# A change to a kernel

A Trainium2 kernel in raw Bass. Each change is traced through the code before it is run; then its result is given, and at the end why.

## The inputs

The reference program's inputs, by name, type and shape:

~~~text
x: float32 [8, 128, 256]
ctx_2048: float32 [8, 128, 256]
mask_1xSxS2_ff0: float32 [1, 128, 128]
L0_xattn_Wq: float32 [256, 2048]
L0_xattn_bq: float32 [2048]
L0_xattn_Wk: float32 [256, 512]
L0_xattn_bk: float32 [512]
L0_xattn_Wv: float32 [256, 512]
L0_xattn_bv: float32 [512]
L0_xattn_Wo: float32 [2048, 256]
L0_xattn_qn_w: float32 [128]
L0_xattn_kn_w: float32 [128]
L0_ffn_gate_weight: float32 [32, 256]
L0_ffn_gate_up_proj: float32 [32, 192, 256]
L0_ffn_down_proj: float32 [32, 256, 96]
L1_xattn_wq: float32 [256, 256]
L1_xattn_bq: float32 [256]
L1_xattn_wkv: float32 [512, 256]
L1_xattn_bkv: float32 [512]
L1_xattn_wp: float32 [256, 256]
L1_xattn_bp: float32 [256]
L1_ffn_gate_w: float32 [1024, 256]
L1_ffn_gate_b: float32 [1024]
L1_ffn_val_w: float32 [1024, 256]
L1_ffn_val_b: float32 [1024]
L1_ffn_out_w: float32 [256, 1024]
L1_ffn_out_b: float32 [256]
~~~

## The kernel

This version passes the check below. Parts that the changes do not touch are left out, as marked.

~~~python
from contextlib import ExitStack
import concourse.bass as bass
from concourse import mybir
P = 128
BANK = 512
F32 = mybir.dt.float32
F32R = mybir.dt.float32r
BF16 = mybir.dt.bfloat16
ALU = mybir.AluOpType
ACT = mybir.ActivationFunctionType
AX_X = mybir.AxisListType.X
B, S, D = 8, 128, 256
T = B * S
KC = D // P
# ... lines 15 to 19 left out
NH1 = 16
HD1 = D // NH1
HC = P // HD1
HIDDEN = 4 * D
RND = 12582912.0
# ... lines 25 to 28 left out
BQ, BP, BG, BV, BO = (slice(a, a + n) for a, n in (
    (0, D), (D, D), (2 * D, HIDDEN), (2 * D + HIDDEN, HIDDEN), (2 * D + 2 * HIDDEN, D)))
LAST_PHASE = 4
class Mem:
# ... lines 33 to 35 left out
    def sb(self, name, shape, dt=F32):
        return self.ctx.enter_context(self.nc.sbuf_tensor(name, shape, dt))
    def sem(self, name):
# ... lines 39 to 48 left out
def constants_and_first_norm(nc, io, k):
    with ExitStack() as ctx:
# ... lines 51 to 54 left out
        rstd = m.sb("a_rstd", [P, B])
        vpe = m.sb("a_vpe", [P, B])
        xn = m.sb("a_xn", [P, B, D])
# ... lines 58 to 65 left out
        def _(sp):
# ... lines 67 to 70 left out
        def _(pool):
# ... lines 72 to 90 left out
        def _(dve):
# ... lines 92 to 102 left out
        def _(pe):
# ... lines 104 to 110 left out
        def _(act):
# ... lines 112 to 118 left out
def layer0_attention(nc, io, k):
    with ExitStack() as ctx:
        m = Mem(nc, ctx)
        ps_s, ps_q, ps_kv, ps_pt, ps_qt, ps_kt, ps_o, ps_y = banks(k)
# ... lines 123 to 141 left out
        ahead = ("qkv_ready", "pt_ready", "ol_ready", "scores_read", "y_added", "exp_done", "sq_done", "qt_ready",
# ... lines 143 to 150 left out
        def done(eng, name, n):
            eng.wait_ge(s[name], n + (2 if name in ahead else 1))
# ... lines 153 to 157 left out
        def stage(b, g, lag, work):
            b, g = (b, g - lag) if g >= lag else (b - 1, g - lag + NKV0)
            if type(b) is not int or 0 <= b < B:
                work(b, g, b * NKV0 + g)
        def program(eng, step, before=None, split=None):
# ... lines 163 to 181 left out
        def _(sp):
# ... lines 183 to 187 left out
        def _(pe):
# ... lines 189 to 202 left out
            def attend(b, g, n):
# ... lines 204 to 259 left out
        def _(dve):
# ... lines 261 to 277 left out
            def invert_sums(b, g, n):
                done(dve, "exp_done", n)
                freed(dve, "probn_done", n)
                nc.vector.reciprocal(rinv[:, :], rsum[:, :]).then_inc(s["rinv_done"], 1)
# ... lines 282 to 294 left out
            def add_bias(b, g, n):
                done(dve, "proj_done", n)
                if type(b) is not int or n >= 2:
                    freed(dve, "q_turned", n - 1)
                    freed(dve, "kn_done", n - 1)
                    freed(dve, "v_ready", n - 1)
                bias = k.bias_a[:, g * 6 * P:(g + 1) * 6 * P]
                nc.vector.tensor_tensor(qkv[:, g % 2, 0:4 * P], ps_q[:, :], bias[:, 0:4 * P], ALU.add)
                nc.vector.tensor_tensor(qkv[:, g % 2, 4 * P:6 * P], ps_kv[:, 0:2 * P], bias[:, 4 * P:6 * P],
                                        ALU.add).then_inc(s["qkv_ready"], 1)
# ... lines 305 to 329 left out
        def _(act):
# ... lines 331 to 336 left out
            def exps(b, g, n):
                done(act, "nmax_done", n)
                freed(act, "probn_done", n)
                for r in range(GH):
                    last = nc.scalar.activation(prob[:, r * P:(r + 1) * P], sc[:, r * P:(r + 1) * P], ACT.Exp,
                                                bias=nmax[:, r:r + 1], accum_out=rsum[:, r:r + 1])
# ... lines 343 to 377 left out
        def _(pool):
            def inverse_norms(b, g, n):
# ... lines 380 to 385 left out
                nc.gpsimd.tensor_tensor(kn[:, :], qkv[:, g % 2, 4 * P:5 * P], rnorm[:, g, 4:5].broadcast_to([P, P]),
                                        ALU.mult).then_inc(s["kn_done"], 1)
            def normed_probs(b, g, n):
                done(pool, "rinv_done", n)
                freed(pool, "p_turned", n)
                nc.gpsimd.tensor_tensor(probn[:, :].rearrange("p (r e) -> p r e", r=GH),
                                        prob[:, :].rearrange("p (r e) -> p r e", r=GH),
                                        rinv[:, :].rearrange("p (r o) -> p r o", o=1).broadcast_to([P, GH, P]),
                                        ALU.mult).then_inc(s["probn_done"], 1)
# ... lines 395 to 397 left out
            def split(g):
                pool.wait_ge(out_hi, g + 1)
                nc.gpsimd.tensor_tensor(k.wa_lo[:, g, OUT], k.wa_raw[:, g % WA_SLOTS, OUT],
                                        k.wa_hi[:, g, OUT].bitcast(F32), ALU.subtract).then_inc(out_lo, 1)
            start_ahead(pool, "probn_done", "kn_done", "rnorm_done")
            program(pool, step, split=split)
def router_and_layer1_keys(nc, io, k):
    with ExitStack() as ctx:
# ... lines 406 to 410 left out
        amax = m.sb("e_amax", [P, 2 * KC])
        scale = m.sb("e_scale", [P, 2 * KC])
        inv = m.sb("e_inv", [P, 2 * KC])
        rounded = m.sb("e_rounded", [P, 2 * KC, D])
# ... lines 415 to 426 left out
        rstd = m.sb("c_rstd", [P, B])
        xn = m.sb("c_xn", [P, B, D])
# ... lines 429 to 454 left out
        s = {n: m.sem(f"c_{n}") for n in names}
        wf_loaded = [m.sem(f"c_wf_loaded{j}") for j in range(3)]
        k.w_loaded = [m.sem(f"d_w_loaded{j}") for j in range(3)]
        block = ctx.enter_context(nc.Block())
        @block.sync
        def _(sp):
# ... lines 461 to 464 left out
            for j in range(3):
                sp.dma_start(k.raw[:, j, :], io["wm"][j]).then_inc(k.w_loaded[j], 16)
# ... lines 467 to 470 left out
            sp.dma_start(k.bias1[:, :], io["bias1"].partition_broadcast(P)).then_inc(s["small_loaded"], 16)
# ... lines 472 to 476 left out
        def _(pool):
            pool.wait_ge(s["mv"], B)
            nc.gpsimd.tensor_scalar(vpe[:, :], mv[:, :, 1], 1e-5, None, ALU.add).then_inc(s["vpe"], 1)
            pool.wait_ge(s["vpe"], 1)
            nc.gpsimd.tensor_tensor(rstd[:, :], vpe[:, :], k.neg_half[:, 0:B], ALU.pow).then_inc(s["rstd"], 1)
            nc.gpsimd.memset(ones[:, :], 1.0).then_inc(s["ones_set"], 1)
            pool.wait_ge(s["kv_hi"], 1)
            nc.gpsimd.tensor_tensor(ctx_lo[:, :, :], k.ctx_t[:, :, :], ctx_hi[:, :, :].bitcast(F32), ALU.subtract).then_inc(s["kv_lo"], 1)
            pool.wait_ge(s["kv_hi"], 2)
            nc.gpsimd.tensor_tensor(wkv_lo[:, :, :], wkv[:, :, :], wkv_hi[:, :, :].bitcast(F32), ALU.subtract).then_inc(s["kv_lo"], 1)
# ... lines 487 to 492 left out
        def _(dve):
# ... lines 494 to 499 left out
            nc.vector.tensor_reduce(amax[:, :], wqp[:, :, :], AX_X, ALU.max, apply_absolute_value=True).then_inc(s["row_scales"], 1)
            nc.vector.memset(prob[:, :, NE:], -1.0)
            dve.wait_ge(s["gw_hi"], 1)
            nc.vector.tensor_tensor(gw_lo[:, :, :], gw[:, :, :], gw_hi[:, :, :].bitcast(F32), ALU.subtract).then_inc(s["gw_lo"], 1)
            dve.wait_ge(s["row_scales"], 1)
            nc.vector.tensor_scalar(scale[:, :], amax[:, :], 1.0 / 127.0, 1e-8, ALU.mult, ALU.max).then_inc(s["row_scales"], 1)
            dve.wait_ge(s["rstd"], 1)
            for t in range(B):
                nc.vector.tensor_scalar(xn[:, t, :], k.x_res[:, t, :], mv[:, t, 0:1], rstd[:, t:t + 1],
                                        ALU.subtract, ALU.mult).then_inc(s["xn_ready"], 1)
            dve.wait_ge(s["row_scales"], 2)
            nc.vector.reciprocal(inv[:, :], scale[:, :]).then_inc(s["row_scales"], 1)
# ... lines 512 to 514 left out
            for t in range(B):
                dve.wait_ge(s["x_hi"], t + 1)
                x_hi = k.xn_hi[:, :, t * P:(t + 1) * P]
                nc.vector.tensor_tensor(k.xn_lo[:, :, t * P:(t + 1) * P], bank[t][:, 0:D].rearrange("p (c n) -> p c n", c=KC),
                                        x_hi.bitcast(F32), ALU.subtract).then_inc(s["x_lo"], 1)
# ... lines 520 to 531 left out
            nc.vector.tensor_tensor(logit[:, :, :], logits, by_token(nmax[:, :], NE), ALU.add).then_inc(s["probs"], 1)
# ... lines 533 to 559 left out
            nc.vector.tensor_tensor(comb[:, :, :], sel[:, :, :], by_token(tinv[:, 1, :], NE), ALU.mult).then_inc(s["comb_ready"], 1)
# ... lines 561 to 570 left out
        def _(act):
            act.wait_ge(s["gw_loaded"], 16)
            nc.scalar.activation(gw_hi[:, :, :], gw[:, :, :], ACT.Copy).then_inc(s["gw_hi"], 1)
            nc.scalar.activation(ctx_hi[:, :, :], k.ctx_t[:, :, :], ACT.Copy).then_inc(s["kv_hi"], 1)
            act.wait_ge(s["wkv_loaded"], 16)
            nc.scalar.activation(wkv_hi[:, :, :], wkv[:, :, :], ACT.Copy).then_inc(s["kv_hi"], 1)
            for t in range(B):
                act.wait_ge(s["x_turned"], t + 1)
                nc.scalar.activation(k.xn_hi[:, :, t * P:(t + 1) * P], bank[t][:, 0:D].rearrange("p (c n) -> p c n", c=KC),
                                     ACT.Copy).then_inc(s["x_hi"], 1)
            act.wait_ge(s["logits_t"], 2)
            nc.scalar.activation(logit_t[:, T // 2:], ps_logit_t[1][0:NE, :], ACT.Copy).then_inc(s["logits_t_kept"], 1)
            act.wait_ge(k.w_loaded[0], 16)
            nc.scalar.activation(k.w_hi[:, 0, :], k.raw[:, 0, :], ACT.Copy).then_inc(s["w_hi"], 1)
# ... lines 585 to 591 left out
            for n in range(4):
                c, half = n // 2, n % 2
                act.wait_ge(s["side_made"], n + 1)
                nc.scalar.activation(k.k1_t[:, c, half * 512:(half + 1) * 512], side[n % 3][:, :], ACT.Identity,
                                     bias=bk[:, c:c + 1]).then_inc(s["side_kept"], 1)
            for n in range(4, 8):
                act.wait_ge(s["side_made"], n + 1)
                nc.scalar.activation(k.v1[:, 2 * (n - 4):2 * (n - 3), :], side[n % 3][:, :].rearrange("p (b d) -> p b d", b=2),
                                     ACT.Copy).then_inc(s["side_kept"], 1)
            act.wait_ge(s["comb_turned"], 1)
            nc.scalar.activation(comb_t[:, T // 2:], ps_comb[1][0:NE, :], ACT.Copy).then_inc(s["comb_kept"], 1)
            for n in range(8, 10):
                act.wait_ge(s["side_made"], n + 1)
                nc.scalar.activation(k.wqp_t[:, n - 8, :, :], side[n % 3][:, :].rearrange("p (c n) -> p c n", c=KC),
                                     ACT.Copy, bias=-RND).then_inc(s["side_kept"], 1)
            act.wait_ge(s["side_made"], 11)
            nc.scalar.activation(k.scale_qp[:, :], side[10 % 3][:, :], ACT.Copy).then_inc(s["side_kept"], 1)
# ... lines 609 to 611 left out
        def _(pe):
# ... lines 613 to 636 left out
            for n in range(4):
                c, half = n // 2, n % 2
                ps = side_free(n)
# ... lines 640 to 646 left out
            for n in range(4, 8):
                ps = side_free(n)
# ... lines 649 to 662 left out
            for n in range(8, 10):
                ps = side_free(n)
# ... lines 665 to 669 left out
            ps = side_free(10)
# ... lines 671 to 678 left out
def experts(nc, io, k):
    with ExitStack() as ctx:
# ... lines 681 to 684 left out
        raw, w_hi, w_lo, w_loaded = k.raw, k.w_hi, k.w_lo, k.w_loaded
# ... lines 686 to 692 left out
        ahead = ("gu_done", "h_done", "down_done", "lo_done", "h_lo_done")
        plain = ("gate_up_done", "silu_done", "h_hi_done", "hi_done", "acc_kept", "y_turned", "y_added",
                 "piece_rounded", "piece_clipped")
        s = {n: m.sem(f"d_{n}") for n in ahead + plain}
        weight_loaded = [m.sem(f"d_weight_loaded{j}") for j in range(3)]
# ... lines 698 to 700 left out
        def done(eng, name, n):
            eng.wait_ge(s[name], n + (2 if name in ahead else 1))
# ... lines 703 to 705 left out
        def stage(i, u, lag, work):
            i, u = (i, u - lag) if u >= lag else (i - 1, u - lag + 6)
            if type(i) is not int or 0 <= i < MT // 3:
                work(i, u // 2, u % 2, i * 6 + u)
# ... lines 710 to 725 left out
        def _(sp):
# ... lines 727 to 742 left out
        def _(pe):
# ... lines 744 to 768 left out
            pe.sem_inc(s["down_done"], 1)
            program(pe, step)
            pe.wait_ge(s["acc_kept"], 4)
            for t in range(B):
                if t >= 4:
                    pe.wait_ge(s["y_added"], t - 3)
                ps = (ps_g + ps_u)[t % 4]
# ... lines 776 to 779 left out
        def _(act):
            def hi_part(i, j):
# ... lines 782 to 784 left out
                nc.scalar.activation(w_hi[:, j, :], raw[:, j, :], ACT.Copy).then_inc(s["hi_done"], 1)
# ... lines 786 to 789 left out
            def h_high(i, j, half, n):
                done(act, "h_done", n)
                freed(act, "down_done", n)
                nc.scalar.activation(h_hi[:, half, :], h[:, half, :], ACT.Copy).then_inc(s["h_hi_done"], 1)
            def step(i, u):
# ... lines 795 to 797 left out
                if type(i) is int and i == 0:
                    nc.scalar.activation(piece(k.wf, u), piece(k.wf, u), ACT.Copy, bias=RND, scale=k.ginv[:, u // 2:u // 2 + 1]
# ... lines 800 to 802 left out
            def integers(n):
                act.wait_ge(s["piece_clipped"], n + 1)
                nc.scalar.activation(piece(k.w_ffn, n), piece(k.wf, n), ACT.Copy, bias=-RND)
            act.sem_inc(s["hi_done"], 1)
# ... lines 807 to 809 left out
            for n in (2, 3):
                nc.scalar.activation(y_t[:, n // 2, n % 2 * HALF:(n % 2 + 1) * HALF], acc[n][:, :], ACT.Copy).then_inc(s["acc_kept"], 1)
        @block.vector
        def _(dve):
            def lo_part(i, j):
                dve.wait_ge(s["hi_done"], i * 3 + (j + 1))
                nc.vector.tensor_tensor(w_lo[:, j, :], raw[:, j, :], w_hi[:, j, :].bitcast(F32),
                                        ALU.subtract).then_inc(s["lo_done"], 1)
            def gate_times_up(i, j, half, n):
                done(dve, "silu_done", n)
                freed(dve, "h_done", n)
                nc.vector.tensor_tensor(gu[:, half, :], silu[:, half, :], ps_u[half][:, :], ALU.mult).then_inc(s["gu_done"], 1)
            def h_low(i, j, half, n):
                done(dve, "h_hi_done", n)
                nc.vector.tensor_tensor(h_lo[:, half, :], h[:, half, :], h_hi[:, half, :].bitcast(F32),
                                        ALU.subtract).then_inc(s["h_lo_done"], 1)
            def step(i, u):
# ... lines 827 to 829 left out
                if type(i) is int and i == 0:
                    dve.wait_ge(s["piece_rounded"], u + 1)
                    nc.vector.tensor_scalar(piece(k.wf, u), piece(k.wf, u), RND + 1.0, RND - 1.0, ALU.min, ALU.max
                                            ).then_inc(s["piece_clipped"], 1)
            dve.sem_inc(s["gu_done"], 1)
            dve.sem_inc(s["lo_done"], 2)
            dve.sem_inc(s["h_lo_done"], 1)
# ... lines 837 to 840 left out
            for t in range(B):
                dve.wait_ge(s["y_turned"], t + 1)
                nc.vector.tensor_tensor(k.x_res[:, t, :], k.x_res[:, t, :], (ps_g + ps_u)[t % 4][:, 0:D],
                                        ALU.add).then_inc(s["y_added"], 1)
        @block.gpsimd
        def _(pool):
            def weigh(i, j, half, n):
# ... lines 848 to 851 left out
                nc.gpsimd.tensor_tensor(h[:, half, :], gu[:, half, :], weight[:, j, half * HALF:(half + 1) * HALF],
                                        ALU.mult).then_inc(s["h_done"], 1)
            pool.sem_inc(s["h_done"], 1)
            program(pool, lambda i, u: stage(i, u, 0, weigh))
def layer1(nc, io, k, out):
    with ExitStack() as ctx:
        m = Mem(nc, ctx)
        QH = NH1 // 4
        VW = P // QH
        FH = HIDDEN // 2
        ps_s = banks(k, 0, 2)
        (ps_t,) = banks(k, 2, 1)
        (ps_turn,) = banks(k, 3, 1)
        ps_g, ps_v, ps_m, ps_o = banks(k, 4, 4)
        ps_m = ps_m[:, 0:D]
        q0 = m.sb("f_q0", [P, D])
        q_t = m.sb("f_q_t", [P, KC, P])
        v_now = m.sb("f_v_now", [P, NH1, VW])
        o_t = m.sb("f_o_t", [P, QH * P])
        kd = m.sb("f_kd", [P, KC, HC, P])
        nmax = m.sb("f_nmax", [P, NH1])
        prob = m.sb("f_prob", [P, NH1, P])
# ... lines 874 to 880 stand in the diff
        mv3 = m.sb("f_mv3", [P, B, 2])
        stats4 = m.sb("f_stats4", [P, 6])
        mv4 = m.sb("f_mv4", [P, 2])
        vpe = m.sb("f_vpe", [P, B])
        rstd3 = m.sb("f_rstd3", [P, B])
        vpe4 = m.sb("f_vpe4", [P, 1])
# ... lines 887 to 904 stand in the diff
        tanh = m.sb("f_tanh", [P, HIDDEN])
        product = m.sb("f_gate_val", [P, HIDDEN])
# ... lines 907 to 923 stand in the diff
            names += [f"{n}{j}" for j in range(count)]
        s = {n: m.sem(f"f_{n}") for n in names}
        block = ctx.enter_context(nc.Block())
        ahead = ("h_kept1", "x_done", "h_turned1", "ffn_out")
        def done(eng, name, b):
            if type(b) is not int or 0 <= b < B:
                eng.wait_ge(s[name], b + (2 if name in ahead else 1))
        def stage(b, work, *args):
            if type(b) is not int or 0 <= b < B:
                work(b, *args)
        def program(eng, step):
            for b in range(-2, 4):
                step(b)
            with eng.Fori(4, B - 2) as b:
# ... lines 938 to 943 stand in the diff
            for c in range(n):
                last = nc.tensor.transpose(ps_turn[:, c * P:(c + 1) * P], src[:, c * P:(c + 1) * P], k.ident[:, :])
            return last
        @block.tensor
        def _(pe):
            def bank_free(*uses):
                for name, b in uses:
                    done(pe, name, b)
            def scores(b, j):
                c = j // 2
                done(pe, "q_kept", b)
# ... lines 955 to 964 left out
            def attend(b, j):
                if j == 0:
                    done(pe, "o", b - 1)
                    done(pe, "v_now", b)
                done(pe, f"quarter_kept{j}", b)
                for r in range(QH):
                    last = nc.tensor.matmul(ps_o[r * VW:(r + 1) * VW, j * P:(j + 1) * P], v_now[:, QH * j + r, :],
                                            prob_t[:, QH * j + r, :], start=True, stop=True, tile_position=(0, r * VW))
                last.then_inc(s[f"pv{j}"], 1)
            def turn_back(b):
                done(pe, "o_t_kept", b)
                for j in range(4):
# ... lines 977 to 984 stand in the diff
                bank_free(("q_kept", b - 1), ("out_read", b - 3))
                for c in range(KC):
                    last = nc.tensor.matmul(ps_m, x3_t[:, c, cols(b, 0, P)], k.wqp_t[:, 0, c, :], start=c == 0, stop=c == KC - 1)
                last.then_inc(s["q_proj"], 1)
            def turn_q(b):
                done(pe, "q_scaled", b)
                for c in range(KC):
# ... lines 992 to 1000 stand in the diff
                for c in range(KC):
# ... lines 1002 to 1009 stand in the diff
                for name, ps, j in (("gate", ps_g, 0), ("val", ps_v, 1)):
                    done(pe, f"{name}{1 - half}", b if half else b - 1)
                    for c in range(KC):
                        at = c * HIDDEN + half * FH
                        last = nc.tensor.matmul(ps[:, :], x4_t[:, c, cols(b, 0, P)], k.w_ffn[:, j, at:at + FH],
# ... lines 1015 to 1026 stand in the diff
                bank_free(("x_done", b - 1), ("out_read", b + 2), ("q_kept", b + 5))
                for c in range(HIDDEN // P):
                    last = nc.tensor.matmul(ps_m, hi_t[:, c * P:(c + 1) * P], k.w_ffn[:, 2, c * D:(c + 1) * D],
                                            start=c == 0, stop=c == HIDDEN // P - 1)
                last.then_inc(s["ffn_out"], 1)
            def step(b):
                stage(b, scores, 0)
                stage(b - 1, turn_probs, 2)
                stage(b - 2, out_proj)
                stage(b - 3, gate_val, 0)
                stage(b - 1, attend, 1)
# ... lines 1038 to 1057 stand in the diff
            pe.sem_inc(s["ffn_out"], 1)
            program(pe, step)
        @block.vector
        def _(dve):
            def maxima(b, j):
                done(dve, f"scores{j}", b)
# ... lines 1064 to 1128 stand in the diff
                done(dve, f"product{half}", b - 1)
                if name == "gate":
                    done(dve, f"tanh{half}", b - 1)
                j, to, ps, bias = (0, gate, ps_g, k.bias1[:, BG]) if name == "gate" else (1, val, ps_v, half_bv)
                nc.vector.scalar_tensor_tensor(to[:, half * FH:(half + 1) * FH], ps[:, :], unit[:, j, bass.ds(b, 1)],
                                               bias[:, half * FH:(half + 1) * FH],
                                               ALU.mult, ALU.add).then_inc(s[f"{name}{half}"], 1)
            def hidden(b, half):
                done(dve, f"tanh{half}", b)
                done(dve, f"product{half}", b)
# ... lines 1139 to 1151 stand in the diff
                done(dve, "h_unit", b)
                nc.vector.scalar_tensor_tensor(x_of(b), ps_m, h_unit[:, 0:1], x_of(b), ALU.mult, ALU.add).then_inc(s["x_done"], 1)
# ... lines 1154 to 1173 stand in the diff
            nc.vector.tensor_scalar(gamma[:, 1:2], k.gamma[:, 1:2], 0.5, None, ALU.mult).then_inc(s["halved"], 1)
            dve.wait_ge(s["halved"], 1)
            for t in range(B):
                nc.vector.bn_stats(stats[:, t, :], k.x_res[:, t, :]).then_inc(s["all_stats"], 1)
# ... lines 1178 to 1184 stand in the diff
        def _(act):
            def exps(b, j):
                done(act, f"nmax{j}", b)
                done(act, f"quarter{j}", b - 1)
                for r in range(QH):
                    i = QH * j + r
                    last = nc.scalar.activation(prob[:, i, :], ps_s[j % 2][:, r * P:(r + 1) * P], ACT.Exp, bias=nmax[:, i:i + 1])
                last.then_inc(s[f"exps{j}"], 1)
            def keep_quarter(b, j):
                done(act, f"quarter{j}", b)
                done(act, f"pv{j}", b - 1)
                nc.scalar.activation(prob_t[:, QH * j:QH * (j + 1), :], ps_t[:, :].rearrange("p (r e) -> p r e", r=QH),
                                     ACT.Copy).then_inc(s[f"quarter_kept{j}"], 1)
            def scale_q(b):
                done(act, "q_proj", b)
                done(act, "q_turned", b - 1)
                done(act, "scale3_kept", b)
                nc.scalar.activation(q0[:, :], ps_m, ACT.Copy, scale=scale3[:, bass.ds(b, 1)]).then_inc(s["q_scaled"], 1)
            def keep_q(b):
                done(act, "q_turned", b)
                done(act, "scores3", b - 1)
                for c in range(KC):
                    last = nc.scalar.activation(q_t[:, c, :], ps_m[:, c * P:(c + 1) * P], ACT.Identity,
                                                bias=k.bq[:, c:c + 1], scale=k.wq_scale[:, c:c + 1])
                last.then_inc(s["q_kept"], 1)
            def keep_o_t(b):
                done(act, "pv3", b)
                done(act, "o_back", b - 1)
                nc.scalar.activation(o_t[:, :], ps_o[:, :], ACT.Copy).then_inc(s["o_t_kept"], 1)
            def keep_x(b, name, to):
                done(act, f"{name}_turned", b)
                nc.scalar.activation(to[:, :, cols(b, 0, P)], ps_turn[:, 0:D].rearrange("p (c n) -> p c n", c=KC), ACT.Copy,
                                     bias=-RND).then_inc(s[f"{name}_kept"], 1)
            def keep_o(b):
                done(act, "o_turned", b)
                done(act, "out", b - 1)
                nc.scalar.activation(oi_t[:, :, :], ps_turn[:, 0:D].rearrange("p (c n) -> p c n", c=KC), ACT.Copy,
                                     bias=-RND).then_inc(s["o_kept"], 1)
            def keep_h(b, j):
                done(act, f"h_turned{j}", b)
# ... lines 1225 to 1230 stand in the diff
                at = slice(half * FH, (half + 1) * FH)
# ... lines 1232 to 1243 stand in the diff
                stage(b, exps, 2)
# ... lines 1245 to 1255 stand in the diff
            def spread_keys(b, c):
                done(pool, f"scores{2 * c + 1}", b - 1)
                keys = k.k1_t[:, c, cols(b, 0, P)].rearrange("p (o e) -> p o e", o=1).broadcast_to([P, HC, P])
                mask = k.head_mask[:, :].rearrange("p (h o) -> p h o", o=1).broadcast_to([P, HC, P])
                nc.gpsimd.tensor_tensor(kd[:, c, :, :], keys, mask, ALU.mult).then_inc(s[f"keys{c}"], 1)
            def spread_values(b):
                done(pool, "pv3", b - 1)
# ... lines 1263 to 1276 stand in the diff
                done(pool, f"h{half}", b - 1)
                at = slice(half * FH, (half + 1) * FH)
                nc.gpsimd.tensor_tensor(product[:, at], gate[:, at], val[:, at], ALU.mult).then_inc(s[f"product{half}"], 1)
            def step(b):
# ... lines 1281 to 1299 stand in the diff
            with sp.Fori(0, B) as b:
                done(sp, "x_done", b)
                sp.dma_start(out[bass.ds(b, 1)].rearrange("o p d -> p (o d)"), x_of(b)).then_inc(s["stored"], 16)
            sp.wait_ge(s["stored"], 16 * B)
def store_result(nc, io, k, out):
    with ExitStack() as ctx:
        m = Mem(nc, ctx)
        stored = m.sem("z_stored")
        block = ctx.enter_context(nc.Block())
        @block.sync
        def _(sp):
            sp.dma_start(out.rearrange("b p d -> p b d"), k.x_res[:, :, :]).then_inc(stored, 16)
            sp.wait_ge(stored, 16)
class Kept:
    pass
def build(nc, io, out):
    with ExitStack() as ctx:
# ... lines 1317 to 1338 left out
        if LAST_PHASE >= 2:
# ... lines 1340 to 1344 left out
            k.scale_qp = m.sb("scale_qp", [P, 2 * D])
            k.bias1 = m.sb("bias1", [P, 3 * D + 2 * HIDDEN])
            k.w_ffn = m.sb("w_ffn", [P, 3, KC * HIDDEN], BF16)
            k.gamma = m.sb("gamma", [P, 3])
            k.bq = m.sb("bq", [P, KC])
            k.wq_scale = m.sb("wq_scale", [P, KC])
            with ExitStack() as ffn0:
                a = Mem(nc, ffn0)
                k.wf = a.sb("wf", [P, 3, KC * HIDDEN])
                k.ginv = a.sb("ginv", [P, 3])
                k.raw = a.sb("wm_raw", [P, 3, WM])
# ... lines 1356 to 1366 left out
def lay_out(i):
    import numpy as np
    a = {n: np.asarray(v) for n, v in i.items()}
# ... lines 1370 to 1411 left out
~~~

## The check

Each version is built for the chip and then run in the instruction-level simulator with its race detector on. The run must end, and the outputs must be finite and agree with the reference within bounds. A version can fail by a data race, a semaphore race, a deadlock, NaN or inf, wrong values, a read of memory that it has not written, or a refusal by the build. The simulator fills memory that was never written with NaN and refuses most reads of bytes that still belong to an earlier tile. The race detector takes semaphore waits and drains, with what follows from them, as order. Queue order serves between TensorE's matmuls and transposes, except in the row-tile case below; on another engine it does not order a compute instruction's write after an earlier compute instruction's read, whatever the distance. It also counts as data races, when nothing orders them, two engines on one PSUM bank and 32-partition quadrant, reads included; two matmuls from different row tiles of one tiling mode into one bank and quadrant; and two Pool instructions in which different Q7 cores both read or both write the same 16 partitions, the cores being counted from each operand's start partition. A wait on an engine's compute instruction covers its earlier compute instructions. Most reads of SBUF or PSUM bytes last written under another tensor's name are refused, padding included.

## Change 1, to the kernel above

~~~diff
--- before.py
+++ after.py
@@ -874,7 +874,6 @@
         prob_t = m.sb("f_prob_t", [P, NH1, P])
         sinv = m.sb("f_sinv", [P, NH1])
         o = m.sb("f_o", [P, D])
-        o_rnd = m.sb("f_o_rnd", [P, D])
         oi_t = m.sb("f_oi_t", [P, KC, P], BF16)
         y = m.sb("f_y", [P, D])
         stats = m.sb("f_stats", [P, B, 6])
@@ -887,18 +886,22 @@
         rstd4 = m.sb("f_rstd4", [P, 1])
         eps = m.sb("f_eps", [P, B])
         scale3 = m.sb("f_scale3", [P, B])
-        scale_now = m.sb("f_scale_now", [P, 1])
         xs = m.sb("f_xs", [P, D])
-        stats4_seen = m.sb("f_stats4_seen", [P, 6])
-        scale4 = m.sb("f_scale4", [P, 1])
+        seen = m.sb("f_seen", [P, 6])
+        minus_one = m.sb("f_minus_one", [P, B])
+        neg_mean3 = m.sb("f_neg_mean3", [P, B])
+        neg_mean4 = m.sb("f_neg_mean4", [P, 1])
+        nmr3 = m.sb("f_nmr3", [P, B])
+        nmr4 = m.sb("f_nmr4", [P, 1])
         unit = m.sb("f_unit", [P, 2, B])
         gamma = m.sb("f_gamma", [P, 2])
         norm = {n: m.sb(f"f_xn{n}", [P, D]) for n in (3, 4)}
-        rnd = {n: m.sb(f"f_rnd{n}", [P, D]) for n in (3, 4)}
+        width = {3: D, 4: D, "o": D, "h": HIDDEN}
+        rnd = {n: m.sb(f"f_rnd_{n}", [P, w]) for n, w in width.items()}
+        scale = {n: m.sb(f"f_scale_{n}", [P, 1]) for n in width}
         amax = {n: m.sb(f"f_amax_{n}", [P, 1]) for n in (3, 4, "o", "h")}
         inv = {n: m.sb(f"f_inv_{n}", [P, 1]) for n in (3, 4, "o", "h")}
-        raw_rnd = {n: m.sb(f"f_raw_rnd_{n}", [P, D]) for n in (3, 4, "o")}
-        o_scale = m.sb("f_o_scale", [P, 1])
+        raw_rnd = {n: m.sb(f"f_raw_rnd_{n}", [P, w]) for n, w in width.items()}
         x3_t = m.sb("f_x3_t", [P, KC, T], BF16)
         x4_t = m.sb("f_x4_t", [P, KC, T], BF16)
         gate = m.sb("f_gate", [P, HIDDEN])
@@ -907,17 +910,13 @@
         half_bv = m.sb("f_half_bv", [P, HIDDEN])
         val = m.sb("f_val", [P, HIDDEN])
         h = m.sb("f_h", [P, HIDDEN])
-        h_scale = m.sb("f_h_scale", [P, 1])
         h_unit = m.sb("f_h_unit", [P, 1])
-        h_rnd0 = m.sb("f_h_rnd0", [P, HIDDEN])
-        h_rnd = m.sb("f_h_rnd", [P, HIDDEN])
         hi_t = m.sb("f_hi_t", [P, HIDDEN], BF16)
-        names = ["halved", "all_stats", "all_mv", "eps_set", "all_vpe", "all_rstd",
-                 "q_proj", "q_scaled", "q_turned", "q_kept", "v_now", "o_t_kept", "o_back", "sinv", "o", "o_amax", "o_scale", "o_inv", "o_raw", "o_rnd",
-                 "o_turned", "o_kept", "out", "out_read", "added", "x_kept",
-                 "xn3", "amax3", "scale3", "inv3", "raw3", "rnd3", "scale3_kept", "x3_turned", "x3_kept", "bias3",
-                 "stats4", "mv4", "vpe4", "rstd4", "xn4", "amax4", "scale4", "inv4", "raw4", "rnd4", "x4_turned", "x4_kept",
-                 "bias4", "units", "h_amax", "h_scale", "h_inv", "h_unit", "h_rnd0", "h_rnd", "ffn_out", "x_done", "stored"]
+        names = ["halved", "all_stats", "all_mv", "eps_set", "all_vpe", "all_rstd", "all_neg_mean", "all_nmr", "neg_mean4", "nmr4",
+                 "q_proj", "q_scaled", "q_turned", "q_kept", "v_now", "o_t_kept", "o_back", "sinv", "o", "o_turned", "o_kept", "out", "out_read", "added", "xn3", "x3_turned", "x3_kept", "bias3",
+                 "scale3_kept", "stats4", "mv4", "vpe4", "rstd4", "xn4", "x4_turned", "x4_kept", "bias4", "units", "h_raw",
+                 "h_unit", "ffn_out", "x_done", "stored"]
+        names += [f"{what}_{n}" for n in (3, 4, "o", "h") for what in ("amax", "scale", "inv", "raw", "rnd")]
         for n, count in (("scores", 4), ("nmax", 4), ("exps", 4), ("quarter", 4), ("quarter_kept", 4), ("pv", 4), ("keys", 2),
                          ("mm_gate", 2), ("mm_val", 2), ("gate", 2), ("val", 2), ("tanh", 2), ("product", 2), ("h", 2), ("h_turned", 2),
                          ("h_kept", 2)):
@@ -938,6 +937,8 @@
                 step(b)
             for b in range(B - 2, B + 4):
                 step(b)
+        def heads_of(ps):
+            return ps[:, :].rearrange("p (h d) -> p h d", h=NH1)
         def x_of(b):
             return k.x_res[:, bass.ds(b, 1), :].rearrange("p o d -> p (o d)")
         def turn(src, n):
@@ -977,8 +978,8 @@
                     last = nc.tensor.transpose(ps_o[:, j * P:(j + 1) * P], o_t[:, j * P:(j + 1) * P], k.ident[:, :])
                 last.then_inc(s["o_back"], 1)
             def turn_x3(b):
-                done(pe, "rnd3", b)
-                bank_free(("x3_kept", b - 1), ("o_kept", b - 4))
+                done(pe, "rnd_3", b)
+                bank_free(("x3_kept", b - 1), ("x4_kept", b - 4), ("o_kept", b - 4))
                 turn(rnd[3], KC).then_inc(s["x3_turned"], 1)
             def q_proj(b):
                 done(pe, "x3_kept", b)
@@ -992,9 +993,9 @@
                     last = nc.tensor.transpose(ps_m[:, c * P:(c + 1) * P], q0[:, c * P:(c + 1) * P], k.ident[:, :])
                 last.then_inc(s["q_turned"], 1)
             def turn_o(b):
-                done(pe, "o_rnd", b)
+                done(pe, "rnd_o", b)
                 bank_free(("o_kept", b - 1), ("x3_kept", b + 3), ("x4_kept", b - 1), ("h_kept1", b - 3))
-                turn(o_rnd, KC).then_inc(s["o_turned"], 1)
+                turn(rnd["o"], KC).then_inc(s["o_turned"], 1)
             def out_proj(b):
                 done(pe, "o_kept", b)
                 bank_free(("out_read", b - 1), ("q_kept", b + 2), ("x_done", b - 3))
@@ -1002,8 +1003,8 @@
                     last = nc.tensor.matmul(ps_m, oi_t[:, c, :], k.wqp_t[:, 1, c, :], start=c == 0, stop=c == KC - 1)
                 last.then_inc(s["out"], 1)
             def turn_x4(b):
-                done(pe, "rnd4", b)
-                bank_free(("o_kept", b), ("x3_kept", b + 4), ("h_kept0", b - 2))
+                done(pe, "rnd_4", b)
+                bank_free(("o_kept", b), ("h_kept0", b - 2))
                 turn(rnd[4], KC).then_inc(s["x4_turned"], 1)
             def gate_val(b, half):
                 done(pe, "x4_kept", b)
@@ -1015,12 +1016,12 @@
                                                 start=c == 0, stop=c == KC - 1)
                     last.then_inc(s[f"mm_{name}{half}"], 1)
             def turn_h(b, j):
-                done(pe, "h_rnd", b)
+                done(pe, "rnd_h", b)
                 if j == 0:
-                    bank_free(("h_kept1", b - 1), ("o_kept", b + 2), ("x3_kept", b + 6))
+                    bank_free(("h_kept1", b - 1), ("o_kept", b + 2), ("x3_kept", b + 5))
                 else:
-                    bank_free(("h_kept0", b), ("x4_kept", b + 2))
-                turn(h_rnd[:, j * FH:(j + 1) * FH], FH // P).then_inc(s[f"h_turned{j}"], 1)
+                    bank_free(("h_kept0", b), ("x4_kept", b + 2), ("x3_kept", b + 6))
+                turn(rnd["h"][:, j * FH:(j + 1) * FH], FH // P).then_inc(s[f"h_turned{j}"], 1)
             def ffn_out(b):
                 for j in range(2):
                     done(pe, f"h_kept{j}", b)
@@ -1038,20 +1039,20 @@
                 stage(b, scores, 1)
                 stage(b - 1, turn_probs, 3)
                 stage(b + 1, q_proj)
-                stage(b + 2, turn_x3)
                 stage(b - 1, attend, 2)
                 stage(b, scores, 2)
                 stage(b, turn_probs, 0)
                 stage(b - 1, attend, 3)
+                stage(b - 3, gate_val, 1)
                 stage(b - 4, turn_h, 0)
-                stage(b - 3, gate_val, 1)
                 stage(b, scores, 3)
                 stage(b - 1, turn_back)
                 stage(b - 2, turn_x4)
                 stage(b + 1, turn_q)
                 stage(b, turn_probs, 1)
+                stage(b + 2, turn_x3)
+                stage(b, attend, 0)
                 stage(b - 4, turn_h, 1)
-                stage(b, attend, 0)
                 stage(b - 1, turn_o)
                 stage(b - 4, ffn_out)
             pe.sem_inc(s["h_turned1"], 1)
@@ -1064,65 +1065,68 @@
                 done(dve, f"exps{j}", b - 1)
                 nc.vector.tensor_reduce(nmax[:, QH * j:QH * (j + 1)], ps_s[j % 2][:, :].rearrange("p (h e) -> p h e", h=QH),
                                         AX_X, ALU.max, negate=True).then_inc(s[f"nmax{j}"], 1)
-            def rounded(b, n, src, scale, low, high, sems, turned):
-                done(dve, sems[0], b)
-                nc.vector.reciprocal(inv[n][:, :], scale).then_inc(s[sems[1]], 1)
-                done(dve, sems[1], b)
-                raw, to = (h_rnd0, h_rnd) if n == "h" else (raw_rnd[n], o_rnd if n == "o" else rnd[n])
-                nc.vector.tensor_scalar(raw[:, :], src, inv[n][:, 0:1], RND, ALU.mult, ALU.add).then_inc(s[sems[2]], 1)
-                done(dve, sems[2], b)
-                done(dve, turned, b - 1)
-                nc.vector.tensor_scalar(to[:, :], raw[:, :], RND + high, RND + low, ALU.min, ALU.max).then_inc(s[sems[3]], 1)
-            def largest(b, n, src, sem):
-                nc.vector.tensor_reduce(amax[n][:, :], src, AX_X, ALU.max, apply_absolute_value=True).then_inc(s[sem], 1)
-                done(dve, sem, b)
-            def round_x3(b):
-                nc.vector.tensor_scalar(norm[3][:, :], x_of(b), mv3[:, bass.ds(b, 1), 0], rstd3[:, bass.ds(b, 1)],
-                                        ALU.subtract, ALU.mult).then_inc(s["xn3"], 1)
-                done(dve, "xn3", b)
-                largest(b, 3, norm[3][:, :], "amax3")
-                scale = scale_now[:, :]
-                nc.vector.tensor_scalar(scale, amax[3][:, :], 1.0 / 127.0, 1e-8, ALU.mult, ALU.max).then_inc(s["scale3"], 1)
-                nc.vector.tensor_scalar(scale3[:, bass.ds(b, 1)], amax[3][:, :], 1.0 / 127.0, 1e-8, ALU.mult, ALU.max
-                                        ).then_inc(s["scale3_kept"], 1)
-                rounded(b, 3, norm[3][:, :], scale, -127.0, 127.0, ("scale3", "inv3", "raw3", "rnd3"), "x3_turned")
+            def largest(b, n):
+                src = {3: norm[3], 4: norm[4], "o": o, "h": h}[n]
+                done(dve, {3: "xn3", 4: "xn4", "o": "o"}.get(n, "h0"), b)
+                if n == "h":
+                    done(dve, "h1", b)
+                nc.vector.tensor_reduce(amax[n][:, :], src[:, :], AX_X, ALU.max, apply_absolute_value=True).then_inc(s[f"amax_{n}"], 1)
+            def scale_of(b, n):
+                done(dve, f"amax_{n}", b)
+                if n in (4, "h"):
+                    steps = (1e-5, 1.0 / 127.0, ALU.max, ALU.mult)
+                else:
+                    steps = (1.0 / 127.0, 1e-8, ALU.mult, ALU.max)
+                nc.vector.tensor_scalar(scale[n][:, :], amax[n][:, :], *steps).then_inc(s[f"scale_{n}"], 1)
+                if n == 3:
+                    nc.vector.tensor_scalar(scale3[:, bass.ds(b, 1)], amax[n][:, :], *steps).then_inc(s["scale3_kept"], 1)
+            def invert_scale(b, n):
+                done(dve, f"scale_{n}", b)
+                if n == "h":
+                    done(dve, "h_raw", b - 1)
+                nc.vector.reciprocal(inv[n][:, :], scale[n][:, :]).then_inc(s[f"inv_{n}"], 1)
+            def over_scale(b, n):
+                src = {3: norm[3], 4: norm[4], "o": o}[n]
+                done(dve, f"inv_{n}", b)
+                nc.vector.tensor_scalar(raw_rnd[n][:, :], src[:, :], inv[n][:, 0:1], RND, ALU.mult, ALU.add).then_inc(s[f"raw_{n}"], 1)
+            def between(b, n):
+                low = -128.0 if n in (4, "h") else -127.0
+                done(dve, "h_raw" if n == "h" else f"raw_{n}", b)
+                done(dve, {3: "x3_turned", 4: "x4_turned", "o": "o_turned", "h": "h_turned1"}[n], b - 1)
+                nc.vector.tensor_scalar(rnd[n][:, :], raw_rnd[n][:, :], RND + 127.0, RND + low, ALU.min, ALU.max
+                                        ).then_inc(s[f"rnd_{n}"], 1)
+            def units(b):
+                for j in range(2):
+                    last = nc.vector.tensor_tensor(unit[:, j, bass.ds(b, 1)], scale[4][:, :], gamma[:, j:j + 1], ALU.mult)
+                last.then_inc(s["units"], 1)
+            def unit_of_h(b):
+                nc.vector.tensor_tensor(h_unit[:, :], scale["h"][:, :], k.gamma[:, 2:3], ALU.mult).then_inc(s["h_unit"], 1)
+            def invert_sums(b):
+                done(dve, "o_back", b)
+                nc.vector.reciprocal(sinv[:, :], heads_of(ps_o)[:, :, HD1]).then_inc(s["sinv"], 1)
             def normed_o(b):
-                done(dve, "o_back", b)
-                heads = ps_o[:, :].rearrange("p (h d) -> p h d", h=NH1)
-                nc.vector.reciprocal(sinv[:, :], heads[:, :, HD1]).then_inc(s["sinv"], 1)
                 done(dve, "sinv", b)
-                nc.vector.tensor_tensor(o[:, :].rearrange("p (h d) -> p h d", h=NH1), heads[:, :, 0:HD1],
+                nc.vector.tensor_tensor(o[:, :].rearrange("p (h d) -> p h d", h=NH1), heads_of(ps_o)[:, :, 0:HD1],
                                         sinv[:, :].rearrange("p (h o) -> p h o", o=1).broadcast_to([P, NH1, HD1]),
                                         ALU.mult).then_inc(s["o"], 1)
-            def round_o(b):
-                done(dve, "o", b)
-                largest(b, "o", o[:, :], "o_amax")
-                nc.vector.tensor_scalar(o_scale[:, :], amax["o"][:, :], 1.0 / 127.0, 1e-8, ALU.mult, ALU.max).then_inc(s["o_scale"], 1)
-                rounded(b, "o", o[:, :], o_scale[:, :], -127.0, 127.0, ("o_scale", "o_inv", "o_raw", "o_rnd"), "o_turned")
             def add_out(b):
                 done(dve, "out", b)
-                nc.vector.scalar_tensor_tensor(y[:, :], ps_m, o_scale[:, :], k.scale_qp[:, D:2 * D],
+                nc.vector.scalar_tensor_tensor(y[:, :], ps_m, scale["o"][:, :], k.scale_qp[:, D:2 * D],
                                                ALU.mult, ALU.mult).then_inc(s["out_read"], 1)
                 done(dve, "out_read", b)
                 done(dve, "bias3", b)
+                done(dve, "bias4", b - 1)
+                done(dve, "xn4", b - 1)
                 nc.vector.tensor_tensor(xs[:, :], x_of(b), y[:, :], ALU.add).then_inc(s["added"], 1)
+            def stats_of_x4(b):
                 done(dve, "added", b)
-                nc.vector.tensor_tensor(x_of(b), x_of(b), y[:, :], ALU.add).then_inc(s["x_kept"], 1)
+                nc.vector.tensor_copy(seen[:, 0:1], xs[:, 0:1])
                 nc.vector.bn_stats(stats4[:, :], xs[:, :]).then_inc(s["stats4"], 1)
+            def mean_of_x4(b):
                 done(dve, "stats4", b)
-                nc.vector.tensor_copy(stats4_seen[:, :], stats4[:, :])
+                done(dve, "nmr4", b - 1)
+                nc.vector.tensor_copy(seen[:, :], stats4[:, :])
                 nc.vector.bn_aggr(mv4[:, :], stats4[:, :]).then_inc(s["mv4"], 1)
-            def round_x4(b):
-                done(dve, "rstd4", b)
-                nc.vector.tensor_scalar(norm[4][:, :], xs[:, :], mv4[:, 0:1], rstd4[:, 0:1],
-                                        ALU.subtract, ALU.mult).then_inc(s["xn4"], 1)
-                done(dve, "xn4", b)
-                largest(b, 4, norm[4][:, :], "amax4")
-                nc.vector.tensor_scalar(scale4[:, :], amax[4][:, :], 1e-5, 1.0 / 127.0, ALU.max, ALU.mult).then_inc(s["scale4"], 1)
-                rounded(b, 4, norm[4][:, :], scale4[:, :], -128.0, 127.0, ("scale4", "inv4", "raw4", "rnd4"), "x4_turned")
-                for j in range(2):
-                    last = nc.vector.tensor_tensor(unit[:, j, bass.ds(b, 1)], scale4[:, :], gamma[:, j:j + 1], ALU.mult)
-                last.then_inc(s["units"], 1)
             def biased(b, name, half):
                 done(dve, f"mm_{name}{half}", b)
                 done(dve, "units", b)
@@ -1139,13 +1143,6 @@
                 at = slice(half * FH, (half + 1) * FH)
                 nc.vector.scalar_tensor_tensor(h[:, at], tanh[:, at], 1.0, product[:, at], ALU.add, ALU.mult
                                                ).then_inc(s[f"h{half}"], 1)
-            def round_h(b):
-                done(dve, "h0", b)
-                done(dve, "h1", b)
-                largest(b, "h", h[:, :], "h_amax")
-                nc.vector.tensor_scalar(h_scale[:, :], amax["h"][:, :], 1e-5, 1.0 / 127.0, ALU.max, ALU.mult).then_inc(s["h_scale"], 1)
-                rounded(b, "h", h[:, :], h_scale[:, :], -128.0, 127.0, ("h_scale", "h_inv", "h_rnd0", "h_rnd"), "h_turned1")
-                nc.vector.tensor_tensor(h_unit[:, :], h_scale[:, :], k.gamma[:, 2:3], ALU.mult).then_inc(s["h_unit"], 1)
             def finish(b):
                 done(dve, "ffn_out", b)
                 done(dve, "bias4", b)
@@ -1154,20 +1151,40 @@
             def step(b):
                 stage(b, maxima, 0)
                 stage(b - 2, add_out)
+                stage(b - 4, hidden, 1)
+                stage(b - 2, stats_of_x4)
                 stage(b - 3, biased, "gate", 0)
+                stage(b - 2, mean_of_x4)
                 stage(b - 3, biased, "val", 0)
+                stage(b - 4, largest, "h")
+                stage(b + 2, largest, 3)
+                stage(b - 4, scale_of, "h")
                 stage(b, maxima, 1)
-                stage(b - 4, hidden, 1)
-                stage(b + 2, round_x3)
-                stage(b - 4, round_h)
+                stage(b - 4, invert_scale, "h")
+                stage(b + 2, scale_of, 3)
+                stage(b - 2, largest, 4)
+                stage(b + 2, invert_scale, 3)
+                stage(b - 2, scale_of, 4)
+                stage(b + 2, over_scale, 3)
+                stage(b - 2, invert_scale, 4)
+                stage(b + 2, between, 3)
                 stage(b, maxima, 2)
-                stage(b - 2, round_x4)
+                stage(b - 2, over_scale, 4)
                 stage(b - 3, hidden, 0)
+                stage(b - 2, between, 4)
+                stage(b - 4, between, "h")
+                stage(b - 4, unit_of_h)
+                stage(b - 2, units)
+                stage(b, maxima, 3)
+                stage(b - 1, invert_sums)
                 stage(b - 3, biased, "gate", 1)
-                stage(b, maxima, 3)
                 stage(b - 1, normed_o)
-                stage(b - 1, round_o)
                 stage(b - 3, biased, "val", 1)
+                stage(b - 1, largest, "o")
+                stage(b - 1, scale_of, "o")
+                stage(b - 1, invert_scale, "o")
+                stage(b - 1, over_scale, "o")
+                stage(b - 1, between, "o")
                 stage(b - 4, finish)
             nc.vector.tensor_scalar(half_bv[:, :], k.bias1[:, BV], 0.5, None, ALU.mult)
             nc.vector.tensor_copy(gamma[:, 0:1], k.gamma[:, 0:1])
@@ -1178,7 +1195,6 @@
             for t in range(B):
                 dve.wait_ge(s["all_stats"], t + 1)
                 nc.vector.bn_aggr(mv3[:, t, :], stats[:, t, :]).then_inc(s["all_mv"], 1)
-            dve.wait_ge(s["all_rstd"], 1)
             dve.sem_inc(s["x_done"], 1)
             program(dve, step)
         @block.scalar
@@ -1225,6 +1241,20 @@
                 done(act, "ffn_out", b - 1)
                 nc.scalar.activation(hi_t[:, j * FH:(j + 1) * FH], ps_turn[:, :], ACT.Copy,
                                      bias=-RND).then_inc(s[f"h_kept{j}"], 1)
+            def norm_x(b, n, src, rstd, nmr):
+                if n == 4:
+                    done(act, "added", b)
+                    done(act, "nmr4", b)
+                done(act, f"raw_{n}", b - 1)
+                nc.scalar.activation(norm[n][:, :], src, ACT.Identity, bias=nmr, scale=rstd).then_inc(s[f"xn{n}"], 1)
+            def norm_x3(b):
+                norm_x(b, 3, x_of(b), rstd3[:, bass.ds(b, 1)], nmr3[:, bass.ds(b, 1)])
+            def norm_x4(b):
+                norm_x(b, 4, xs[:, :], rstd4[:, 0:1], nmr4[:, 0:1])
+            def over_scale_h(b):
+                done(act, "inv_h", b)
+                done(act, "rnd_h", b - 1)
+                nc.scalar.activation(raw_rnd["h"][:, :], h[:, :], ACT.Copy, bias=RND, scale=inv["h"][:, 0:1]).then_inc(s["h_raw"], 1)
             def tanhs(b, half):
                 done(act, f"gate{half}", b)
                 done(act, f"h{half}", b - 1)
@@ -1232,12 +1262,14 @@
                 nc.scalar.activation(tanh[:, at], gate[:, at], ACT.Tanh, scale=0.5).then_inc(s[f"tanh{half}"], 1)
             def step(b):
                 stage(b - 1, keep_quarter, 2)
+                stage(b + 2, norm_x3)
                 stage(b, exps, 0)
                 stage(b - 3, tanhs, 0)
                 stage(b - 1, keep_quarter, 3)
                 stage(b + 1, scale_q)
-                stage(b + 2, keep_x, "x3", x3_t)
+                stage(b - 2, norm_x4)
                 stage(b, exps, 1)
+                stage(b - 4, over_scale_h)
                 stage(b, keep_quarter, 0)
                 stage(b - 1, keep_o_t)
                 stage(b - 4, keep_h, 0)
@@ -1245,11 +1277,13 @@
                 stage(b - 2, keep_x, "x4", x4_t)
                 stage(b + 1, keep_q)
                 stage(b, keep_quarter, 1)
+                stage(b + 2, keep_x, "x3", x3_t)
                 stage(b - 4, keep_h, 1)
                 stage(b - 3, tanhs, 1)
                 stage(b, exps, 3)
                 stage(b - 1, keep_o)
             act.sem_inc(s["h_kept1"], 1)
+            act.wait_ge(s["all_nmr"], 1)
             program(act, step)
         @block.gpsimd
         def _(pool):
@@ -1263,14 +1297,22 @@
                 heads = lambda a: a.rearrange("p (h d) -> p h d", h=NH1)
                 v_b = k.v1[:, bass.ds(b, 1), :].rearrange("p o (h d) -> p (o h) d", h=NH1)
                 nc.gpsimd.tensor_tensor(v_now[:, :, 0:HD1], v_b, heads(k.bv[:, :]), ALU.add).then_inc(s["v_now"], 1)
-            def add_bias(b, after, bias, sem):
-                done(pool, after, b)
-                nc.gpsimd.tensor_tensor(x_of(b), x_of(b), k.bias1[:, bias], ALU.add).then_inc(s[sem], 1)
+            def add_bias3(b):
+                done(pool, "xn3", b)
+                nc.gpsimd.tensor_tensor(x_of(b), x_of(b), k.bias1[:, BP], ALU.add).then_inc(s["bias3"], 1)
+            def add_bias4(b):
+                done(pool, "added", b)
+                nc.gpsimd.tensor_tensor(x_of(b), xs[:, :], k.bias1[:, BO], ALU.add).then_inc(s["bias4"], 1)
             def invert_std(b):
                 done(pool, "mv4", b)
                 nc.gpsimd.tensor_tensor(vpe4[:, :], mv4[:, 1:2], eps[:, 0:1], ALU.add).then_inc(s["vpe4"], 1)
+                nc.gpsimd.tensor_tensor(neg_mean4[:, :], mv4[:, 0:1], minus_one[:, 0:1], ALU.mult).then_inc(s["neg_mean4"], 1)
                 done(pool, "vpe4", b)
+                done(pool, "xn4", b - 1)
                 nc.gpsimd.tensor_tensor(rstd4[:, :], vpe4[:, :], k.neg_half[:, 0:1], ALU.pow).then_inc(s["rstd4"], 1)
+                done(pool, "rstd4", b)
+                done(pool, "neg_mean4", b)
+                nc.gpsimd.tensor_tensor(nmr4[:, :], neg_mean4[:, :], rstd4[:, :], ALU.mult).then_inc(s["nmr4"], 1)
             def times(b, half):
                 done(pool, f"gate{half}", b)
                 done(pool, f"val{half}", b)
@@ -1281,19 +1323,24 @@
                 stage(b, spread_keys, 1)
                 stage(b - 2, invert_std)
                 stage(b - 3, times, 0)
-                stage(b + 1, add_bias, "xn3", BP, "bias3")
+                stage(b - 2, add_bias4)
+                stage(b + 1, add_bias3)
                 stage(b + 1, spread_keys, 0)
                 stage(b, spread_values)
-                stage(b - 2, add_bias, "x_kept", BO, "bias4")
                 stage(b - 3, times, 1)
             nc.gpsimd.memset(eps[:, :], 1e-5).then_inc(s["eps_set"], 1)
+            nc.gpsimd.memset(minus_one[:, :], -1.0).then_inc(s["eps_set"], 1)
             nc.gpsimd.memset(v_now[:, :, HD1 + 1:], 0.0)
             nc.gpsimd.memset(v_now[:, :, HD1:HD1 + 1], 1.0)
             pool.wait_ge(s["all_mv"], B)
-            pool.wait_ge(s["eps_set"], 1)
+            pool.wait_ge(s["eps_set"], 2)
             nc.gpsimd.tensor_tensor(vpe[:, :], mv3[:, :, 1], eps[:, :], ALU.add).then_inc(s["all_vpe"], 1)
             pool.wait_ge(s["all_vpe"], 1)
+            nc.gpsimd.tensor_tensor(neg_mean3[:, :], mv3[:, :, 0], minus_one[:, :], ALU.mult).then_inc(s["all_neg_mean"], 1)
             nc.gpsimd.tensor_tensor(rstd3[:, :], vpe[:, :], k.neg_half[:, 0:B], ALU.pow).then_inc(s["all_rstd"], 1)
+            pool.wait_ge(s["all_rstd"], 1)
+            pool.wait_ge(s["all_neg_mean"], 1)
+            nc.gpsimd.tensor_tensor(nmr3[:, :], neg_mean3[:, :], rstd3[:, :], ALU.mult).then_inc(s["all_nmr"], 1)
             program(pool, step)
         @block.sync
         def _(sp):
~~~

### Trace

1. Hunks in order.
 - Buffers: `o_rnd`, `scale_now`, `o_scale`, `h_scale`, `h_rnd0`, `h_rnd` give way to the dicts `rnd`, `scale`, `raw_rnd`. New small tensors are `seen`, `minus_one`, `neg_mean3/4`, `nmr3/4`.
 - Names: the semaphores become `amax_n`, `scale_n`, `inv_n`, `raw_n`, `rnd_n`, plus `h_raw`, `nmr4`, `all_nmr` and others.
 - PE: `turn_x3`, `turn_o`, `turn_x4`, `turn_h` get new waits on `ps_turn`, and the stage order moves.
 - Vector: the rounding chains are cut into single stages and interleaved; `add_out` writes only `xs`.
 - Scalar: it gains `norm_x3`, `norm_x4`, `over_scale_h`.
 - Pool: `add_bias4` writes `x_of(b)` from `xs`; `invert_std` also makes `nmr4`; the preamble makes `nmr3`.

2. Names. `names` lists `h_raw`, and the comprehension also creates `raw_h`, which is unused. `h_raw`, `rnd_h`, `inv_h`, `raw_3`, `raw_4` and `raw_o` all have incrementers. No wait lacks a semaphore.

3. Preamble. Does the Scalar engine read `rstd3` and `nmr3` before they are written? `act.wait_ge(s["all_nmr"], 1)` comes before `program`, and Pool issues `nmr3` after waiting on `all_rstd` and `all_neg_mean`. `minus_one` is covered by `eps_set` at 2. Both are written before the read.

4. `ps_turn` order on PE. In step b the uses run `turn_h` 0 (item b-4), `turn_x4` (b-2), `turn_x3` (b+2), `turn_h` 1 (b-4), `turn_o` (b-1). The waits are: `turn_x4` on `h_kept0` of b-4; `turn_x3` on `x4_kept` of b-2 (its item minus 4); `turn_h` 1 on `x3_kept` of b+2; `turn_o` on `h_kept1` of b-4; and the next step's `turn_h` 0, item b-3, on `o_kept` of b-1. Each use waits for the reader of the one before it. Scalar's keep stages run in the same order, h0, x4, x3, h1, o, so the rotation closes without a cycle.

5. Deadlock through the new Scalar stages. `over_scale_h(b-4)` follows `exps(b,1)` on Scalar and waits `inv_h`. Vector issues `invert_scale` "h" after `maxima(b,1)`, which needs `scores1`, issued early on PE. `norm_x4(b-2)` waits `nmr4`, which Pool makes from `mv4`, and `mean_of_x4` precedes `maxima(b,1)` on Vector. `largest(b-2, 4)` comes after `invert_scale` "h". PE's `turn_h` 0 waits `rnd_h`; everything Vector needs from PE before that, `scores2` and the halves 0 of gate and val among it, PE issues earlier. No cycle shows.

6. `xs`, `stats4`, `mv4`, `rstd4`. `add_out(b)` waits `bias4` and `xn4` of b-1 before overwriting `xs`; the Vector read by `bn_stats` was waited through `stats4`. `bn_aggr` waits `nmr4` of b-1 before `mv4` is rewritten. Pool waits `xn4` of b-1 before rewriting `rstd4` and `nmr4`. `neg_mean4` and `vpe4` are rewritten only after `mv4` of b, which itself follows `nmr4` of b-1. Every reader here has a wait.

7. `x_of(b)`. `add_bias3` waits `xn3`, so Scalar's read is finished. `add_out` waits `bias3`; `add_bias4` waits `added`; `finish` waits `bias4`. The sum x + BP + y + BO is unchanged.

8. `h`. Its reader used to be Vector alone. Now Scalar reads it in `nc.scalar.activation(raw_rnd["h"][:, :], h[:, :], ACT.Copy, bias=RND, scale=inv["h"][:, 0:1])`. The writer is `hidden(b, half)` on Vector, whose waits are only `done(dve, f"tanh{half}", b)` and `done(dve, f"product{half}", b)`. Is the next item's `hidden` held behind this Scalar read?

9. Middle trip, step 4. Vector's order is: `hidden(0,1)`, `largest` h(0), `scale_of` h(0), `maxima(4,1)`, `invert_scale` h(0), `scale_of` 3(6, dropped because b+2 is symbolic only inside the loop, where it runs), `largest` 4(2), and on to `maxima(4,2)`, `over_scale` 4(2), `hidden(1,0)`, `between` 4(2), `between` h(0). The wait on `h_raw` of item 0 stands in `between` h(0), after `hidden(1,0)`. So `hidden(1,0)` writes `h[:, 0:FH]` with that wait still to come.

10. Correction to step 9: at b=4, B=8, b+2 is 6, below B, so stage 3 runs for item 6; nothing was dropped. The order stands.

11. Can another wait cover it?
 - `tanh0` of item 1: Scalar issues `tanhs(1,0)` in step 4 before `scale_q`, `norm_x4`, `exps(4,1)` and `over_scale_h(0)`. A wait covers only earlier instructions, so it does not reach.
 - `product0` of item 1: Pool's `times(1,0)` waits `gate0`, `val0` of 1 and `h0` of 0, and the Pool stages before it wait on `scores3` of 3, `mv4` of 2 and `xn4` of 1. None follows `over_scale_h(0)`.
 - `largest` 4(2) waits `xn4` of 2, from `norm_x4`, also before `over_scale_h(0)` on Scalar.
 - `between` 3(6) waits `x3_turned` of 5, from the previous step.
 - `maxima(4,2)` waits `scores2` of 4 and `exps2` of 3. Part of `scores` is left out; its bank `ps_s[0]` was last read by `exps(4,0)`, before `over_scale_h(0)`. The first Scalar result after `over_scale_h(0)` is `quarter_kept0` of 4, which needs `turn_probs(4,0)`, issued on PE after `scores(4,2)`. A PE wait on it inside `scores(4,2)` would stall for ever, so no hidden wait on it there can be the missing order.

12. So Scalar's read of `h[:, 0:FH]` for item 0 and Vector's write of the same bytes for item 1 have no order between them. Engines run independently and meet only through semaphores, as the Trainium skill's architecture page ("The Big Picture") states. Half 1 is safe: `hidden(1,1)` is issued in step 5, after `between` h(0) waited `h_raw`.

13. Remaining places. `raw_rnd["h"]` is rewritten after `rnd_h` of b-1; `inv["h"]` after `h_raw` of b-1; `norm[3]` and `norm[4]` after `raw_n` of b-1. `scale["o"]` is read by `add_out` in the step before its next rewrite is issued, later in that same step. The Scalar operands with `[P, 1]` scale and bias fit what the skill's ScalarE page allows.

14. Weighing. No build refusal, hang or unwritten read showed. The missing order on `h` between `over_scale_h(b-4)` and `hidden(b-3, 0)` holds on every schedule and recurs from step 4 on. If the write wins in time, values would also be wrong, but the detector should meet the unordered pair first. The forecast is a data race on `f_h`.

Verdict before the run: it fails with a data race (chance of passing: 5 in 100).

### Result

The version failed with a data race.

~~~text
RaceCondition: Single-core race (core 0)
WRITE(f_h) without proper synchronization with prior op READ(f_h) which is Activation instruction #620, but this WRITE is only synchronized with Activation instructions through #615.
Prior Instruction I-5265 : ACT Activation wait:S[f_rnd_h]>=R[Activation_tmp_5262] out=[dt.float32@f_raw_rnd_h_set:[[1024, 128], [1, 1024]]] in=[dt.float32@f_h_set:[[1024, 128], [1, 1024]], 12582912, dt.float32@f_inv_h_set:[[1, 128], [1, 1]], 0] func=ActivationFunctionType.Copy  update:S[f_h_raw]++1
Current Instruction I-4518 : DVE TensorScalarPtr wait:S[f_product0]>=R[DVE_tmp_4430] out=[dt.float32@f_h_set:[[1024, 128], [1, 512]]] in=[dt.float32@f_tanh_set:[[1024, 128], [1, 512]], 1, dt.float32@f_gate_val_set:[[1024, 128], [1, 512]]] op0=AluOpType.add reverse0=False op1=AluOpType.mult reverse1=False apply_transpose=False is_tensor_scalar_addr=False is_scalar_tensor_tensor=True is_tensor_tensor_scan=False negate_second_output=False  update:S[f_h0]++1
~~~

## Trying a fix

Trace steps 8 to 12 found this: the READ of `f_h` is `over_scale_h` (#620, I-5265), and the `f_product0` WRITE (I-4518) is `hidden` half 0, synchronized only through #615. A repair must make `hidden` wait for the previous item's `h_raw`.

~~~diff
--- before.py
+++ after.py
@@ -1141,4 +1141,5 @@
                 done(dve, f"tanh{half}", b)
                 done(dve, f"product{half}", b)
+                done(dve, "h_raw", b - 1)
                 at = slice(half * FH, (half + 1) * FH)
                 nc.vector.scalar_tensor_tensor(h[:, at], tanh[:, at], 1.0, product[:, at], ALU.add, ALU.mult
~~~

The wait puts every write of `h` behind the Scalar read of the previous item. Item 0 skips it. The new risk is a cycle, but `over_scale_h` of that item needs `inv_h`, `nmax1` and `nmr4`, whose Vector producers all precede `hidden` half 0 in the step; half 1 waits for an earlier step. No buffer or count changes. What remains is a second race in the reordered stages that this one hid. Chance of passing: 85 in 100.

The patched version passed the check.

The run confirms that the added wait removes the reported race and that the whole version passes; it was not run on a chip. The patch cures the fault. It gives up the overlap of `over_scale_h` with the next item's half 0 `hidden`. For half 1 the wait is redundant, since `between` for "h" already waited. The forecast's "whose Vector producers" is false for `nmr4`: Pool makes it, from Vector's `mv4`. "A repair must make `hidden` wait" is too strict: a wait on that `h_raw` on Vector after `invert_scale` "h" and before `hidden` half 0 gives the same order.

## Why change 1 failed

The deciding rule is that engines meet only through semaphores (the Trainium skill, The Big Picture). Before the change Vector both read and rewrote `h`, and `rounded` held `done(dve, sems[2], b)`, a wait on the reading instruction, before its last instruction.

On a chip the write can land during the read, so harm is possible; not run.

The trace in hindsight. The deciding steps 8, 11 and 12 hold, and so does the stage order that step 9 gives: reader on Scalar, late wait in `between`, no other wait covering half 0.

Step 9 is false in "dropped because b+2 is symbolic only inside the loop": at b = 4 item 6 is below B = 8 and runs, as step 10 corrects. Step 1's "`add_out` writes only `xs`" is also inexact: it still writes `y`, and it no longer writes `x_of(b)`. Step 1 is also false in giving `turn_o` and `turn_x4` new waits on `ps_turn`: the `bank_free` of `turn_o` is unchanged, and that of `turn_x4` only loses `("x3_kept", b + 4)`.

Step 11 rests partly on the left-out lines of `scores`, argued by a cycle rather than seen; the race message settles that no wait covered the read. The failing run stopped at the race and left step 4's rotation and step 5's deadlock check open. The patched version keeps those lines and ran to its end without a race or a deadlock.

To carry over. When a read moves to another engine, find the next write of that buffer and check that the write is ordered after the new read by waits or drains and what follows from them, such as a wait on the reader or on a later compute instruction of its engine, or a chain of waits through other engines. A wait that the writing engine reaches only after the write does not count.
